# Hand-scheduled five-engine ViT block (patch embedding, 16-head attention, fp8 feed-forward) with all semaphores and PSUM banks placed by hand

A Trainium2 kernel in raw Bass, reviewed for correctness before it was run.

## The reference

~~~python
import numpy as np
import jax
import jax.numpy as jnp
def _softmax(x, axis=-1):
    return jax.nn.softmax(x, axis=axis)
def _gelu(x):
    return jax.nn.gelu(x, approximate=True)
def _silu(x):
    return jax.nn.silu(x)
def _sigmoid(x):
    return jax.nn.sigmoid(x)
def _layernorm(x, axis=-1, eps=1e-05):
    m = jnp.mean(x, axis=axis, keepdims=True)
    v = jnp.var(x, axis=axis, keepdims=True)
    return (x - m) / jnp.sqrt(v + eps)
def _scatter_add(tgt, idx, src, axis=0):
    return tgt.at[idx].add(src)
def _segment_sum(src, seg, n):
    return jax.ops.segment_sum(src, seg, n)
kernel_name = 'mk_vit_tower_cls_d1_tok_img1024_r4_c936fc'
def setup_inputs(seed: int=0):
    np.random.seed(seed)
    _w = jnp.asarray
    def _rec_inputs():
        import jax
        import jax.numpy as jnp
        _rk = jax.random.key(seed)
        x = -0.000356955 + 1 * jax.random.normal(jax.random.fold_in(_rk, 1), (16, 3, 112, 112), jnp.float32)
        cls_tok = 0.02 * jax.random.normal(jax.random.fold_in(_rk, 5), (1, 1, 256), jnp.float32)
        return (x, cls_tok)
    x, cls_tok = _rec_inputs()
    def _L0_tok_setup():
        import jax, jax.numpy as jnp
        import numpy as np
        PH, PW = (16, 16)
        key = jax.random.key(seed)
        k1, k2 = jax.random.split(key)
        B, C, H, W_ = (128, 3, 224, 224)
        embed_dim = 256
        patch_dim = C * PH * PW
        x = jax.random.normal(k1, (B, C, H, W_), dtype=jnp.float32)
        W = jax.random.normal(k2, (embed_dim, patch_dim), dtype=jnp.float32) * 0.02
        b = jnp.zeros((embed_dim,), dtype=jnp.float32)
        return {'x': x, 'W': W, 'b': b}
    _L0_tok_all = _L0_tok_setup()
    _L0_tok_in = {k: v for k, v in _L0_tok_all.items() if k in ('W', 'b')}
    del _L0_tok_all
    def _L0_attn_setup():
        import math
        import jax, jax.numpy as jnp
        import numpy as np
        HEADS = 16
        key = jax.random.key(seed)
        k1, k2, k3, k4, k5 = jax.random.split(key, 5)
        B, S, D = (2, 512, 256)
        return {'x': jax.random.normal(k1, (B, S, D), dtype=jnp.float32), 'Wqkv': jax.random.normal(k2, (3 * D, D), dtype=jnp.float32) * (1.0 / math.sqrt(D)), 'bqkv': jax.random.normal(k3, (3 * D,), dtype=jnp.float32) * 0.02, 'Wo': jax.random.normal(k4, (D, D), dtype=jnp.float32) * (1.0 / math.sqrt(D)), 'bo': jax.random.normal(k5, (D,), dtype=jnp.float32) * 0.02}
    _L0_attn_all = _L0_attn_setup()
    _L0_attn_in = {k: v for k, v in _L0_attn_all.items() if k in ('Wqkv', 'bqkv', 'Wo', 'bo')}
    del _L0_attn_all
    def _L0_ffn_setup():
        import jax, jax.numpy as jnp
        import numpy as np
        EXP_W, MAN_W = (4, 3)
        EXP_MAC, MAN_MAC = (5, 10)
        B, S, D = (8, 512, 256)
        H = 4 * D
        def float_quantize(x, exp, man):
            bias = 2 ** (exp - 1) - 1
            min_exp = 1 - bias
            max_val = (2.0 - 2.0 ** (-man)) * 2.0 ** bias
            ax = jnp.abs(x)
            e = jnp.floor(jnp.log2(jnp.where(ax > 0, ax, 1.0)))
            e = jnp.maximum(e, float(min_exp))
            scale = jnp.exp2(e - man)
            q = jnp.round(x / scale) * scale
            q = jnp.where(jnp.abs(q) > max_val, jnp.sign(x) * jnp.inf, q)
            return jnp.where(ax == 0, x, q)
        key = jax.random.key(seed)
        k = jax.random.split(key, 5)
        return {'x': jax.random.normal(k[0], (B, S, D), dtype=jnp.float32), 'w1': jax.random.normal(k[1], (H, D), dtype=jnp.float32) * 0.02, 'b1': jax.random.normal(k[2], (H,), dtype=jnp.float32) * 0.02, 'w2': jax.random.normal(k[3], (D, H), dtype=jnp.float32) * 0.02, 'b2': jax.random.normal(k[4], (D,), dtype=jnp.float32) * 0.02}
    _L0_ffn_all = _L0_ffn_setup()
    _L0_ffn_in = {k: v for k, v in _L0_ffn_all.items() if k in ('w1', 'b1', 'w2', 'b2')}
    del _L0_ffn_all
    return {'x': x, 'cls_tok': cls_tok, 'L0_tok_W': _L0_tok_in['W'], 'L0_tok_b': _L0_tok_in['b'], 'L0_attn_Wqkv': _L0_attn_in['Wqkv'], 'L0_attn_bqkv': _L0_attn_in['bqkv'], 'L0_attn_Wo': _L0_attn_in['Wo'], 'L0_attn_bo': _L0_attn_in['bo'], 'L0_ffn_w1': _L0_ffn_in['w1'], 'L0_ffn_b1': _L0_ffn_in['b1'], 'L0_ffn_w2': _L0_ffn_in['w2'], 'L0_ffn_b2': _L0_ffn_in['b2']}
def reference(x, cls_tok, L0_tok_W, L0_tok_b, L0_attn_Wqkv, L0_attn_bqkv, L0_attn_Wo, L0_attn_bo, L0_ffn_w1, L0_ffn_b1, L0_ffn_w2, L0_ffn_b2):
    import jax
    import jax.numpy as jnp
    def _L0_tok_ref(x, W, b):
        import jax, jax.numpy as jnp
        import numpy as np
        PH, PW = (16, 16)
        B, C, H, Wd = x.shape
        nh, nw = (H // PH, Wd // PW)
        p = x.reshape(B, C, nh, PH, nw, PW).transpose(0, 2, 4, 1, 3, 5)
        p = p.reshape(B, nh * nw, C * PH * PW)
        return jnp.einsum('bnp,dp->bnd', p, W) + b
    def _L0_attn_ref(x, Wqkv, bqkv, Wo, bo):
        import math
        import jax, jax.numpy as jnp
        import numpy as np
        HEADS = 16
        B, S, D = x.shape
        H = HEADS
        hd = D // H
        qkv = x @ Wqkv.T + bqkv
        qkv = qkv.reshape(B, H, S, 3 * hd)
        q, k, v = jnp.split(qkv, 3, axis=-1)
        scores = jnp.einsum('bhsd,bhtd->bhst', q, k) * (1.0 / math.sqrt(hd))
        attn = jax.nn.softmax(scores, axis=-1)
        vals = jnp.einsum('bhst,bhtd->bhsd', attn, v)
        vals = vals.reshape(B, S, D)
        return vals @ Wo.T + bo
    def _L0_ffn_ref(x, w1, b1, w2, b2):
        import jax, jax.numpy as jnp
        import numpy as np
        EXP_W, MAN_W = (4, 3)
        EXP_MAC, MAN_MAC = (5, 10)
        B, S, D = (8, 512, 256)
        H = 4 * D
        def float_quantize(x, exp, man):
            bias = 2 ** (exp - 1) - 1
            min_exp = 1 - bias
            max_val = (2.0 - 2.0 ** (-man)) * 2.0 ** bias
            ax = jnp.abs(x)
            e = jnp.floor(jnp.log2(jnp.where(ax > 0, ax, 1.0)))
            e = jnp.maximum(e, float(min_exp))
            scale = jnp.exp2(e - man)
            q = jnp.round(x / scale) * scale
            q = jnp.where(jnp.abs(q) > max_val, jnp.sign(x) * jnp.inf, q)
            return jnp.where(ax == 0, x, q)
        h = jax.nn.relu(jnp.einsum('bsd,hd->bsh', x, w1) + b1)
        hq = float_quantize(h, EXP_W, MAN_W)
        wq = float_quantize(w2, EXP_W, MAN_W)
        bq = float_quantize(b2, EXP_MAC, MAN_MAC)
        out = jnp.einsum('bsh,dh->bsd', hq, wq) + bq
        out = float_quantize(out, EXP_MAC, MAN_MAC)
        return out
    h = _L0_tok_ref(x, L0_tok_W, L0_tok_b)
    h = jnp.concatenate([jnp.broadcast_to(cls_tok, (h.shape[0], 1, h.shape[2])), h], axis=1)
    h = h + _L0_attn_ref(_layernorm(h, axis=-1), L0_attn_Wqkv, L0_attn_bqkv, L0_attn_Wo, L0_attn_bo)
    h = h + _L0_ffn_ref(_layernorm(h, axis=-1), L0_ffn_w1, L0_ffn_b1, L0_ffn_w2, L0_ffn_b2)
    return h
_drawn_inputs = setup_inputs
def setup_inputs(seed=0):
    import zlib
    import numpy as np
    out = dict(_drawn_inputs(seed))
    spreads = {'L0_tok_b': (0.0, 0.1)}
    factors = {'L0_attn_bqkv': 3.516, 'L0_ffn_b1': 3.585}
    for name, (base, spread) in spreads.items():
        noise = np.random.default_rng([zlib.crc32(name.encode()), seed]).standard_normal(out[name].shape)
        drawn = base * np.exp(spread * noise) if base else spread * noise
        out[name] = jnp.asarray(drawn.astype(out[name].dtype))
    for name, factor in factors.items():
        out[name] = (out[name] * factor).astype(out[name].dtype)
    return out
~~~

## The kernel

A first version; none has passed the check yet.

The kernel computes the whole transformer layer for 16 images as eight tiles of 100 tokens, pipelined across PE, DVE, ACT and Pool with explicit semaphores. Each tile is split into four 25-token groups, one per 32-partition quadrant, so that the reference's unpermuted reshape of QKV into heads becomes DVE 32x32 transposes and each quadrant holds exactly eight heads. Softmax denominators come from a column of ones beside V. The feed-forward's second product runs in native fp8, with fp16 rounding of its output, to reproduce the reference's float quantisation.

~~~python
from contextlib import ExitStack
import concourse.bass as bass
from concourse import mybir
ALU = mybir.AluOpType
ACT = mybir.ActivationFunctionType
AX_X = mybir.AxisListType.X
F32 = mybir.dt.float32
F16 = mybir.dt.float16
F8 = mybir.dt.float8e4
P = 128
IMAGES, TOKENS, D = 16, 50, 256
TILE = 2 * TOKENS
TILES = IMAGES * TOKENS // TILE
PATCH_DIM = 768
KP = PATCH_DIM // P
KD = D // P
HEADS, HD = 16, 16
CHUNK = 3 * HD
QKV = HEADS * CHUNK
QUADS, QTOK = 4, 25
ROWS = QTOK * HEADS
QH = ROWS // TOKENS
SLOT = 64
LEAD = SLOT - TOKENS
FF = 4 * D
KF = FF // P
HALF = TILES // 2
EPS = 1e-5
SCALE = float(HD) ** -0.5
BIASES = D + QKV + D + D
def build(nc, xt, wt, wqkvt, wot, w1t, w2t, b1t, bias_rows, constants, out):
    with ExitStack() as ctx:
        def sb(name, shape, dt=F32):
            return ctx.enter_context(nc.sbuf_tensor(name, shape, dt))
        def sem(name):
            return ctx.enter_context(nc.semaphore(name))
        x_sb = sb("x_sb", [P, TILES, KP, TILE])
        w_sb = sb("w_sb", [P, KP, D])
        wqkv_sb = sb("wqkv_sb", [P, KD, QKV])
        wo_sb = sb("wo_sb", [P, KD, D])
        w1_sb = sb("w1_sb", [P, KD, FF])
        w2_sb = sb("w2_sb", [P, KF, D])
        w2_q = sb("w2_q", [P, KF, D], F8)
        b1_sb = sb("b1_sb", [P, KF])
        rows_sb = sb("rows_sb", [2, BIASES])
        const_sb = sb("const_sb", [P, 3 * P])
        ident = const_sb[:, 0:P]
        pick_cls = const_sb[0:2, P:P + TILE]
        pick_row0 = const_sb[0:2, 2 * P:3 * P]
        tok_add = sb("tok_add", [TILE, D])
        bqkv_sb = sb("bqkv_sb", [P, QKV])
        bo_sb = sb("bo_sb", [TILE, D])
        b2_q = sb("b2_q", [TILE, D], F16)
        minus_half = sb("minus_half", [TILE, 1])
        h0 = sb("h0", [TILE, 2, D])
        h0_bo = sb("h0_bo", [TILE, TILES, D])
        h1 = sb("h1", [TILE, TILES, D])
        stats = sb("stats", [TILE, 2, 2, 6])
        mv = sb("mv", [TILE, 2, 2, 2])
        var_eps = sb("var_eps", [TILE, 2, 2])
        rstd = sb("rstd", [TILE, 2, 2])
        xn = sb("xn", [TILE, 2, D])
        xn2 = sb("xn2", [TILE, 2, D])
        xnT = sb("xnT", [P, 2, KD, QUADS, 32])
        qkv_sb = sb("qkv_sb", [P, 2, QKV])
        qT = sb("qT", [P, 2, 512])
        kT = sb("kT", [P, 2, LEAD + 512])
        v_sb = sb("v_sb", [P, 2, 16, 32])
        shifted = sb("shifted", [P, 2, QH // 2, 2 * TOKENS])
        probs = sb("probs", [P, 2, QH // 2, P])
        probsT = sb("probsT", [P, 2, QH, TOKENS])
        att = sb("att", [P, 2, HEADS, 32])
        rsum = sb("rsum", [P, 2, HEADS])
        rmax = sb("rmax", [P, 2, QH])
        vals = sb("vals", [P, 2, HEADS, HD])
        valsT = sb("valsT", [P, 2, KD, QUADS, QTOK])
        xn2T = sb("xn2T", [P, KD, TILES, TILE])
        hq = sb("hq", [P, 2, KF, HALF, TILE], F8)
        ff16 = sb("ff16", [TILE, 2, D], F16)
        out_sb = sb("out_sb", [TILE, TILES, D])
        psum = ctx.enter_context(nc.psum_tensor("psum", [P, 8, 512], F32))
        p_scores = psum[:, 0:2, :].rearrange("p b (g s) -> p b g s", s=SLOT)
        p_vT = psum[:, 2, :]
        p_proj = psum[0:TILE, 3, 0:D]
        p_probsT = psum[:, 2:4, :]
        p_patch = psum[0:TILE, 4, 0:D]
        p_att = psum[:, 4, :]
        p_wide = psum[:, 5:7, :]
        p_turn1 = psum[:, 5, 0:KD * TILE]
        p_turn2 = psum[:, 6, 0:KD * TILE]
        p_valsT = psum[:, 7, 0:KD * P]
        p_ff2 = psum[0:TILE, 0:2, 0:D]
        x_in = [sem(f"x_in{t}") for t in range(TILES)]
        w_in = sem("w_in")
        wqkv_in = sem("wqkv_in")
        wo_in = sem("wo_in")
        w1_in = sem("w1_in")
        w2_in = sem("w2_in")
        const_in = sem("const_in")
        b1_in = sem("b1_in")
        out_stored = sem("out_stored")
        pe_bias = sem("pe_bias")
        pe_patch = sem("pe_patch")
        pe_turn1 = sem("pe_turn1")
        pe_qkv = sem("pe_qkv")
        pe_vT = sem("pe_vT")
        pe_scores = sem("pe_scores")
        pe_probsT = sem("pe_probsT")
        pe_att0 = sem("pe_att0")
        pe_att = sem("pe_att")
        pe_valsT = sem("pe_valsT")
        pe_proj = sem("pe_proj")
        pe_turn2 = sem("pe_turn2")
        pe_ff1 = sem("pe_ff1")
        pe_ff2 = sem("pe_ff2")
        dve_init = sem("dve_init")
        dve_bias = sem("dve_bias")
        h0_done = sem("h0_done")
        stats1_done = sem("stats1_done")
        mv1_done = sem("mv1_done")
        xn_done = sem("xn_done")
        qkv_done = sem("qkv_done")
        qT_done = sem("qT_done")
        kT_done = sem("kT_done")
        max_done = sem("max_done")
        shifted_done = sem("shifted_done")
        att_turned = sem("att_turned")
        rsum_done = sem("rsum_done")
        vals_done = sem("vals_done")
        h1_done = sem("h1_done")
        stats2_done = sem("stats2_done")
        mv2_done = sem("mv2_done")
        xn2_done = sem("xn2_done")
        ff16_done = sem("ff16_done")
        xnT_done = sem("xnT_done")
        v_done = sem("v_done")
        probs_done = sem("probs_done")
        probsT_done = sem("probsT_done")
        valsT_done = sem("valsT_done")
        xn2T_done = sem("xn2T_done")
        hq_done = sem("hq_done")
        pool_init = sem("pool_init")
        w2q_done = sem("w2q_done")
        eps1_done = sem("eps1_done")
        rstd1_done = sem("rstd1_done")
        h0bo_done = sem("h0bo_done")
        eps2_done = sem("eps2_done")
        rstd2_done = sem("rstd2_done")
        out_done = sem("out_done")
        ff1_at = {5: [(0, 0), (0, 1), (0, 2)], 6: [(0, 3), (0, 4), (0, 5)], 7: [(0, 6), (0, 7)]}
        ff1_before = [sum(len(v) for i, v in ff1_at.items() if i < at) for at in range(TILES + 1)]
        ff1_order = [(h, m) for h in range(2) for m in range(KF)]
        block = ctx.enter_context(nc.Block())
        @block.sync
        def _(sp):
            sp.dma_start(const_sb[:, :], constants).then_inc(const_in, 16)
            sp.dma_start(rows_sb[:, :], bias_rows).then_inc(const_in, 16)
            sp.dma_start(w_sb[:, :, :], wt).then_inc(w_in, 16)
            sp.dma_start(x_sb[:, 0], xt[0]).then_inc(x_in[0], 16)
            sp.dma_start(x_sb[:, 1], xt[1]).then_inc(x_in[1], 16)
            sp.dma_start(wqkv_sb[:, :, :], wqkvt).then_inc(wqkv_in, 16)
            sp.dma_start(x_sb[:, 2], xt[2]).then_inc(x_in[2], 16)
            sp.dma_start(wo_sb[:, :, :], wot).then_inc(wo_in, 16)
            for t in range(3, TILES):
                sp.dma_start(x_sb[:, t], xt[t]).then_inc(x_in[t], 16)
            sp.dma_start(b1_sb[:, :], b1t).then_inc(b1_in, 16)
            sp.dma_start(w1_sb[:, :, :], w1t).then_inc(w1_in, 16)
            sp.dma_start(w2_sb[:, :, :], w2t).then_inc(w2_in, 16)
            for t in range(TILES):
                sp.wait_ge(out_done, t + 1)
                sp.dma_start(out[t * TILE:(t + 1) * TILE, :], out_sb[:, t]).then_inc(out_stored, 16)
            sp.wait_ge(out_stored, 16 * TILES)
        @block.tensor
        def _(pe):
            def bias():
                pe.wait_ge(const_in, 32)
                a, b, c = D, D + QKV, D + QKV + D
                pe.matmul(psum[0:TILE, 2, 0:D], pick_cls, rows_sb[:, 0:a], start=True, stop=True)
                pe.matmul(psum[0:TILE, 2, D:2 * D], pick_row0[:, 0:TILE], rows_sb[:, b:c], start=True, stop=True)
                pe.matmul(psum[0:TILE, 3, 0:D], pick_row0[:, 0:TILE], rows_sb[:, c:c + D], start=True, stop=True)
                for n in range(2):
                    last = pe.matmul(p_wide[:, n, 0:QKV // 2], pick_row0,
                                     rows_sb[:, a + n * QKV // 2:a + (n + 1) * QKV // 2], start=True, stop=True)
                last.then_inc(pe_bias, 1)
            def patch(t):
                if t == 0:
                    pe.wait_ge(w_in, 16)
                pe.wait_ge(x_in[t], 16)
                if t == 0:
                    pe.wait_ge(dve_init, 1)
                else:
                    pe.wait_ge(h0_done, t)
                if t >= 3:
                    pe.wait_ge(att_turned, t - 2)
                for k in range(KP):
                    last = pe.matmul(p_patch, x_sb[:, t, k, :], w_sb[:, k, :], start=(k == 0), stop=(k == KP - 1))
                last.then_inc(pe_patch, 1)
            def turn1(t):
                pe.wait_ge(xn_done, t + 1)
                if t == 0:
                    pe.wait_ge(dve_bias, 1)
                else:
                    pe.wait_ge(qkv_done, t)
                for k in range(KD):
                    last = pe.transpose(p_turn1[:, k * TILE:(k + 1) * TILE], xn[:, t % 2, k * P:(k + 1) * P],
                                        ident[0:TILE, 0:TILE])
                last.then_inc(pe_turn1, 1)
            def qkv(t):
                if t == 0:
                    pe.wait_ge(wqkv_in, 16)
                pe.wait_ge(xnT_done, t + 1)
                if t >= 3:
                    pe.wait_ge(xn2T_done, t - 2)
                if t >= 1 and ff1_before[t - 1]:
                    pe.wait_ge(hq_done, ff1_before[t - 1])
                for n in range(2):
                    for k in range(KD):
                        last = pe.matmul(p_wide[:, n, 0:QKV // 2], xnT[:, t % 2, k].rearrange("p j n -> p (j n)"),
                                         wqkv_sb[:, k, n * QKV // 2:(n + 1) * QKV // 2],
                                         start=(k == 0), stop=(k == KD - 1))
                last.then_inc(pe_qkv, 1)
            def scores(t):
                pe.wait_ge(kT_done, t + 1)
                if t == 0:
                    pe.wait_ge(dve_init, 1)
                if t >= 1:
                    pe.wait_ge(shifted_done, 2 * t)
                for b in range(2):
                    for g in range(QH):
                        for a in range(2):
                            j = 2 * b + a
                            head = slice(TOKENS * g, TOKENS * (g + 1))
                            last = pe.matmul(p_scores[64 * a:64 * a + TOKENS, b, g, 0:TOKENS],
                                             qT[32 * j:32 * j + HD, t % 2, head],
                                             kT[32 * j:32 * j + HD, t % 2, LEAD + TOKENS * g:LEAD + TOKENS * (g + 1)], start=True, stop=True)
                    last.then_inc(pe_scores, 1)
            def turn_v(t):
                if t >= 1:
                    pe.wait_ge(probsT_done, 2 * t - 1)
                else:
                    pe.wait_ge(dve_bias, 1)
                for i in range(QH // 2):
                    pair = kT[:, t % 2, 2 * TOKENS * i:2 * TOKENS * i + P]
                    last = pe.transpose(p_vT[:, i * P:(i + 1) * P], pair, ident)
                last.then_inc(pe_vT, 1)
            def turn_probs(t):
                pe.wait_ge(v_done, t + 1)
                for b in range(2):
                    if b and t >= 1:
                        pe.wait_ge(h1_done, t)
                    pe.wait_ge(probs_done, 2 * t + b + 1)
                    for i in range(QH // 2):
                        last = pe.transpose(p_probsT[:, b, i * P:(i + 1) * P], probs[:, b, i, :], ident)
                    last.then_inc(pe_probsT, 1)
            def attend(t):
                pe.wait_ge(v_done, t + 1)
                pe.wait_ge(probsT_done, 2 * t + 2)
                if t >= 1:
                    pe.wait_ge(att_turned, t)
                pe.wait_ge(h0_done, min(TILES, t + 3))
                for odd in range(2):
                    if odd:
                        pe.wait_ge(pe_att0, t + 1)
                    for i in range(QH // 2):
                        for j in range(QUADS):
                            g = 2 * i + odd
                            rows = slice(64, 64 + TOKENS) if odd else slice(0, 64)
                            last = pe.matmul(p_att[32 * j:32 * j + 32, TOKENS * g:TOKENS * (g + 1)],
                                             v_sb[rows, t % 2, QUADS * i + j, :],
                                             probsT[rows, j // 2, 2 * i + j % 2, :], start=True, stop=True)
                    last.then_inc(pe_att if odd else pe_att0, 1)
            def turn_vals(t):
                pe.wait_ge(vals_done, t + 1)
                if t >= 1:
                    pe.wait_ge(valsT_done, t)
                for k in range(KD):
                    heads = vals[:, t % 2, 8 * k:8 * k + 8, :].rearrange("p c d -> p (c d)")
                    last = pe.transpose(p_valsT[:, k * P:(k + 1) * P], heads, ident)
                last.then_inc(pe_valsT, 1)
            def project(t):
                if t == 0:
                    pe.wait_ge(wo_in, 16)
                    pe.wait_ge(dve_bias, 1)
                pe.wait_ge(valsT_done, t + 1)
                pe.wait_ge(probsT_done, 2 * t + 2)
                for k in range(KD):
                    last = pe.matmul(p_proj, valsT[:, t % 2, k].rearrange("p j n -> p (j n)"), wo_sb[:, k, :],
                                     start=(k == 0), stop=(k == KD - 1))
                last.then_inc(pe_proj, 1)
            def turn2(t):
                pe.wait_ge(xn2_done, t + 1)
                pe.wait_ge(qkv_done, min(TILES, t + 3))
                if ff1_before[t + 1]:
                    pe.wait_ge(hq_done, ff1_before[t + 1])
                for k in range(KD):
                    last = pe.transpose(p_turn2[:, k * TILE:(k + 1) * TILE], xn2[:, t % 2, k * P:(k + 1) * P],
                                        ident[0:TILE, 0:TILE])
                last.then_inc(pe_turn2, 1)
            def ff1(h, m):
                n = ff1_order.index((h, m))
                at = TILES if h else [i for i in ff1_at if (h, m) in ff1_at[i]][0]
                pe.wait_ge(w1_in, 16)
                pe.wait_ge(xnT_done, min(TILES, at + 3))
                pe.wait_ge(xn2T_done, at)
                if n >= 2:
                    pe.wait_ge(hq_done, n - 1)
                for k in range(KD):
                    last = pe.matmul(p_wide[:, n % 2, 0:HALF * TILE], w1_sb[:, k, m * P:(m + 1) * P],
                                     xn2T[:, k, HALF * h:HALF * (h + 1)].rearrange("p t n -> p (t n)"),
                                     start=(k == 0), stop=(k == KD - 1))
                last.then_inc(pe_ff1, 1)
            def ff2(t):
                pe.wait_ge(w2q_done, 1)
                pe.wait_ge(hq_done, KF * (t // HALF + 1))
                pe.wait_ge(shifted_done, 2 * TILES)
                if t >= 2:
                    pe.wait_ge(ff16_done, t - 1)
                for k in range(KF):
                    last = pe.matmul(p_ff2[:, t % 2], hq[:, t // HALF, k, t % HALF, :], w2_q[:, k, :],
                                     start=(k == 0), stop=(k == KF - 1))
                last.then_inc(pe_ff2, 1)
            bias()
            patch(0)
            patch(1)
            turn1(0)
            qkv(0)
            turn1(1)
            for i in range(TILES):
                scores(i)
                if i >= 1:
                    turn_vals(i - 1)
                turn_v(i)
                if i + 2 < TILES:
                    patch(i + 2)
                if i >= 1:
                    project(i - 1)
                if i + 1 < TILES:
                    qkv(i + 1)
                turn_probs(i)
                attend(i)
                if i + 2 < TILES:
                    turn1(i + 2)
                if i >= 1:
                    turn2(i - 1)
                for h, m in ff1_at.get(i, []):
                    ff1(h, m)
            ff2(0)
            turn_vals(TILES - 1)
            project(TILES - 1)
            for t in range(1, HALF):
                ff2(t)
            turn2(TILES - 1)
            for m in range(KF):
                ff1(1, m)
            for t in range(HALF, TILES):
                ff2(t)
        @block.vector
        def _(dve):
            dve.memset(psum[:, 0:2, :].rearrange("p b n -> p (b n)"), 0.0)
            dve.memset(p_att, 1.0).then_inc(dve_init, 1)
            def bias():
                dve.wait_ge(pe_bias, 1)
                dve.tensor_copy(tok_add[:, :], psum[0:TILE, 2, 0:D])
                dve.tensor_copy(bo_sb[:, :], psum[0:TILE, 2, D:2 * D])
                dve.tensor_copy(b2_q[:, :], psum[0:TILE, 3, 0:D])
                dve.tensor_copy(bqkv_sb[:, :].rearrange("p (n c) -> p n c", n=2),
                                p_wide[:, :, 0:QKV // 2]).then_inc(dve_bias, 1)
                dve.wait_ge(dve_bias, 1)
            def add_tokens(t):
                dve.wait_ge(pe_patch, t + 1)
                if t >= 2:
                    dve.wait_ge(h0bo_done, t - 1)
                dve.tensor_tensor(h0[:, t % 2], p_patch, tok_add[:, :], ALU.add).then_inc(h0_done, 1)
                dve.wait_ge(h0_done, t + 1)
                if t >= 2:
                    dve.wait_ge(rstd1_done, t - 1)
                dve.bn_stats(stats[:, 0, t % 2], h0[:, t % 2]).then_inc(stats1_done, 1)
                dve.wait_ge(stats1_done, t + 1)
                dve.bn_aggr(mv[:, 0, t % 2], stats[:, 0, t % 2]).then_inc(mv1_done, 1)
            def normalise1(t):
                dve.wait_ge(rstd1_done, t + 1)
                if t >= 2:
                    dve.wait_ge(pe_turn1, t - 1)
                dve.tensor_scalar(xn[:, t % 2], h0[:, t % 2], mv[:, 0, t % 2, 0:1], rstd[:, 0, t % 2:t % 2 + 1],
                                  ALU.subtract, ALU.mult).then_inc(xn_done, 1)
            def turn_qk(t):
                dve.wait_ge(pe_qkv, t + 1)
                if t >= 2:
                    dve.wait_ge(kT_done, t - 1)
                slot = qkv_sb[:, t % 2]
                dve.tensor_tensor(slot.rearrange("p (n c) -> p n c", n=2), p_wide[:, :, 0:QKV // 2],
                                  bqkv_sb[:, :].rearrange("p (n c) -> p n c", n=2), ALU.add).then_inc(qkv_done, 1)
                dve.wait_ge(qkv_done, t + 1)
                if t >= 2:
                    dve.wait_ge(pe_scores, 2 * (t - 1))
                    dve.wait_ge(pe_vT, t - 1)
                by_chunk = slot.rearrange("p (c e) -> p c e", e=CHUNK)
                dve.transpose(qT[:, t % 2].rearrange("p (n c) -> p c n", c=HEADS),
                              by_chunk[:, :, 0:32]).then_inc(qT_done, 1)
                dve.transpose(kT[:, t % 2, LEAD:].rearrange("p (n c) -> p c n", c=HEADS),
                              by_chunk[:, :, HD:HD + 32]).then_inc(kT_done, 1)
            def shift(t, b):
                n = 2 * t + b
                dve.wait_ge(pe_scores, n + 1)
                if n >= 2:
                    dve.wait_ge(shifted_done, n - 1)
                    dve.wait_ge(probs_done, n - 1)
                s = p_scores[:, b, :, 0:TOKENS]
                dve.reduce_max(rmax[:, b], s, AX_X).then_inc(max_done, 1)
                dve.wait_ge(max_done, n + 1)
                m = rmax[:, b, :].unsqueeze(2).to_broadcast([P, QH, TOKENS])
                dve.tensor_tensor(shifted[:, b].rearrange("p i (g s) -> p (i g) s", s=TOKENS), s, m, ALU.subtract).then_inc(shifted_done, 1)
            def divide(t):
                dve.wait_ge(pe_att, t + 1)
                if t >= 2:
                    dve.wait_ge(vals_done, t - 1)
                    dve.wait_ge(pe_valsT, t - 1)
                dve.transpose(att[:, t % 2], p_att.rearrange("p (n c) -> p c n", c=HEADS)).then_inc(att_turned, 1)
                dve.wait_ge(att_turned, t + 1)
                dve.reciprocal(rsum[:, t % 2], att[:, t % 2, :, HD]).then_inc(rsum_done, 1)
                dve.wait_ge(rsum_done, t + 1)
                r = rsum[:, t % 2, :].unsqueeze(2).to_broadcast([P, HEADS, HD])
                dve.tensor_tensor(vals[:, t % 2], att[:, t % 2, :, 0:HD], r, ALU.mult).then_inc(vals_done, 1)
            def add_attention(t):
                dve.wait_ge(pe_proj, t + 1)
                dve.wait_ge(h0bo_done, t + 1)
                dve.tensor_tensor(h1[:, t], p_proj, h0_bo[:, t], ALU.add).then_inc(h1_done, 1)
                dve.wait_ge(h1_done, t + 1)
                if t >= 2:
                    dve.wait_ge(rstd2_done, t - 1)
                dve.bn_stats(stats[:, 1, t % 2], h1[:, t]).then_inc(stats2_done, 1)
                dve.wait_ge(stats2_done, t + 1)
                dve.bn_aggr(mv[:, 1, t % 2], stats[:, 1, t % 2]).then_inc(mv2_done, 1)
            def normalise2(t):
                dve.wait_ge(rstd2_done, t + 1)
                if t >= 2:
                    dve.wait_ge(pe_turn2, t - 1)
                dve.tensor_scalar(xn2[:, t % 2], h1[:, t], mv[:, 1, t % 2, 0:1], rstd[:, 1, t % 2:t % 2 + 1],
                                  ALU.subtract, ALU.mult).then_inc(xn2_done, 1)
            def round_out(t):
                dve.wait_ge(pe_ff2, t + 1)
                if t >= 2:
                    dve.wait_ge(out_done, t - 1)
                dve.tensor_tensor(ff16[:, t % 2], p_ff2[:, t % 2], b2_q[:, :], ALU.add).then_inc(ff16_done, 1)
            bias()
            add_tokens(0)
            normalise1(0)
            add_tokens(1)
            normalise1(1)
            turn_qk(0)
            for i in range(TILES):
                if i >= 1:
                    divide(i - 1)
                shift(i, 0)
                shift(i, 1)
                if i >= 1:
                    add_attention(i - 1)
                if i + 2 < TILES:
                    add_tokens(i + 2)
                if i + 1 < TILES:
                    turn_qk(i + 1)
                if i >= 1:
                    normalise2(i - 1)
                if i + 2 < TILES:
                    normalise1(i + 2)
            divide(TILES - 1)
            round_out(0)
            add_attention(TILES - 1)
            round_out(1)
            normalise2(TILES - 1)
            for t in range(2, TILES):
                round_out(t)
        @block.scalar
        def _(act):
            def copy_turned1(t):
                act.wait_ge(pe_turn1, t + 1)
                if t == 0:
                    act.wait_ge(pool_init, 2)
                if t >= 2:
                    act.wait_ge(pe_qkv, t - 1)
                act.activation(xnT[:, t % 2, :, :, 0:QTOK],
                               p_turn1.rearrange("p (k j n) -> p k j n", k=KD, n=QTOK),
                               ACT.Copy).then_inc(xnT_done, 1)
            def copy_v(t):
                act.wait_ge(pe_vT, t + 1)
                if t == 0:
                    act.wait_ge(pool_init, 3)
                if t >= 2:
                    act.wait_ge(pe_att, t - 1)
                act.activation(v_sb[:, t % 2, :, 0:HD], p_vT.rearrange("p (u e) -> p u e", e=32)[:, :, HD:32],
                               ACT.Copy).then_inc(v_done, 1)
            def exponentials(t, b):
                n = 2 * t + b
                act.wait_ge(shifted_done, n + 1)
                if n >= 2:
                    act.wait_ge(pe_probsT, n - 1)
                act.activation(probs[:, b, :, LEAD:LEAD + 2 * TOKENS], shifted[:, b], ACT.Exp, scale=SCALE).then_inc(probs_done, 1)
            def copy_probs(t, b):
                n = 2 * t + b
                act.wait_ge(pe_probsT, n + 1)
                if t >= 1:
                    act.wait_ge(pe_att, t)
                act.activation(probsT[:, b], p_probsT[:, b, :].rearrange("p (g s) -> p g s", s=SLOT)[:, :, 0:TOKENS],
                               ACT.Copy).then_inc(probsT_done, 1)
            def copy_vals(t):
                act.wait_ge(pe_valsT, t + 1)
                if t >= 2:
                    act.wait_ge(pe_proj, t - 1)
                turned = p_valsT.rearrange("p (k j n) -> p (k j) n", k=KD, n=32)[:, :, 0:QTOK]
                act.activation(valsT[:, t % 2].rearrange("p k j n -> p (k j) n"), turned,
                               ACT.Copy).then_inc(valsT_done, 1)
            def copy_turned2(t):
                act.wait_ge(pe_turn2, t + 1)
                act.activation(xn2T[:, :, t], p_turn2.rearrange("p (k n) -> p k n", k=KD), ACT.Copy).then_inc(xn2T_done, 1)
            def relu(h, m):
                n = ff1_order.index((h, m))
                if n == 0:
                    act.wait_ge(b1_in, 16)
                act.wait_ge(pe_ff1, n + 1)
                act.activation(hq[:, h, m].rearrange("p t n -> p (t n)"), p_wide[:, n % 2, 0:HALF * TILE], ACT.Relu,
                               bias=b1_sb[:, m:m + 1], saturate=False).then_inc(hq_done, 1)
            copy_turned1(0)
            copy_turned1(1)
            for i in range(TILES):
                if i >= 1:
                    copy_vals(i - 1)
                copy_v(i)
                exponentials(i, 0)
                exponentials(i, 1)
                copy_probs(i, 0)
                copy_probs(i, 1)
                if i + 2 < TILES:
                    copy_turned1(i + 2)
                if i >= 1:
                    copy_turned2(i - 1)
                for h, m in ff1_at.get(i, []):
                    relu(h, m)
            copy_vals(TILES - 1)
            copy_turned2(TILES - 1)
            for m in range(KF):
                relu(1, m)
        @block.gpsimd
        def _(pool):
            pool.memset(minus_half[:, :], -0.5)
            pool.memset(v_sb[:, :, :, :], 0.0).then_inc(pool_init, 1)
            pool.memset(xnT[:, :, :, :, :], 0.0)
            pool.memset(kT[:, :, 0:LEAD], 0.0)
            pool.memset(probs[:, :, :, :], 0.0).then_inc(pool_init, 1)
            pool.wait_ge(pool_init, 2)
            pool.memset(v_sb[:, :, :, HD:HD + 1], 1.0).then_inc(pool_init, 1)
            def rstd_of(norm, t, mv_done, eps_done, rstd_done):
                pool.wait_ge(mv_done, t + 1)
                pool.tensor_scalar(var_eps[:, norm, t % 2:t % 2 + 1], mv[:, norm, t % 2, 1:2], EPS, 0.0,
                                   ALU.add, ALU.add).then_inc(eps_done, 1)
                pool.wait_ge(eps_done, t + 1)
                pool.tensor_tensor(rstd[:, norm, t % 2:t % 2 + 1], var_eps[:, norm, t % 2:t % 2 + 1],
                                   minus_half[:, :], ALU.pow).then_inc(rstd_done, 1)
            def norm1(t):
                if t >= 2:
                    pool.wait_ge(xn_done, t - 1)
                rstd_of(0, t, mv1_done, eps1_done, rstd1_done)
                if t == 0:
                    pool.wait_ge(dve_bias, 1)
                pool.tensor_tensor(h0_bo[:, t], h0[:, t % 2], bo_sb[:, :], ALU.add).then_inc(h0bo_done, 1)
            def norm2(t):
                if t >= 2:
                    pool.wait_ge(xn2_done, t - 1)
                rstd_of(1, t, mv2_done, eps2_done, rstd2_done)
            def finish(t):
                pool.wait_ge(ff16_done, t + 1)
                pool.tensor_tensor(out_sb[:, t], ff16[:, t % 2], h1[:, t], ALU.add).then_inc(out_done, 1)
            norm1(0)
            norm1(1)
            for i in range(TILES):
                if i == 3:
                    pool.wait_ge(w2_in, 16)
                    pool.tensor_copy(w2_q[:, :, :], w2_sb[:, :, :], saturate=False).then_inc(w2q_done, 1)
                if i >= 1:
                    norm2(i - 1)
                if i + 2 < TILES:
                    norm1(i + 2)
            finish(0)
            norm2(TILES - 1)
            for t in range(1, TILES):
                finish(t)
def kernel(x, cls_tok, L0_tok_W, L0_tok_b, L0_attn_Wqkv, L0_attn_bqkv, L0_attn_Wo, L0_attn_bo,
           L0_ffn_w1, L0_ffn_b1, L0_ffn_w2, L0_ffn_b2):
    import numpy as np
    import concourse.bacc as bacc
    from concourse.bass_utils import run_bass_kernel_spmd as run
    def blocks(w):
        w = np.asarray(w)
        return np.ascontiguousarray(w.reshape(-1, P, w.shape[1]).transpose(1, 0, 2))
    side = np.asarray(x).shape[2] // 16
    cols = np.zeros((PATCH_DIM, IMAGES, TOKENS), np.float32)
    cols[:, :, 1:] = (np.asarray(x).reshape(IMAGES, 3, side, 16, side, 16).transpose(1, 3, 5, 0, 2, 4)
                      .reshape(PATCH_DIM, IMAGES, TOKENS - 1))
    rows = np.zeros((2, BIASES), np.float32)
    rows[0] = np.concatenate([np.asarray(cls_tok).reshape(-1), np.asarray(L0_attn_bqkv),
                              np.asarray(L0_attn_bo), np.asarray(L0_ffn_b2)])
    rows[1, 0:D] = np.asarray(L0_tok_b)
    constants = np.zeros((P, 3 * P), np.float32)
    constants[:, 0:P] = np.eye(P)
    constants[0, P:P + TILE:TOKENS] = 1
    constants[1, P:P + TILE] = 1
    constants[1, P:P + TILE:TOKENS] = 0
    constants[0, 2 * P:] = 1
    arrays = {
        "xt": np.ascontiguousarray(cols.reshape(KP, P, TILES, TILE).transpose(2, 1, 0, 3)),
        "wt": blocks(np.asarray(L0_tok_W).T),
        "wqkvt": blocks(np.asarray(L0_attn_Wqkv).T),
        "wot": blocks(np.asarray(L0_attn_Wo).T),
        "w1t": blocks(np.asarray(L0_ffn_w1).T),
        "w2t": blocks(np.asarray(L0_ffn_w2).T),
        "b1t": np.ascontiguousarray(np.asarray(L0_ffn_b1).reshape(KF, P).T),
        "bias_rows": rows,
        "constants": constants,
    }
    nc = bacc.Bacc("TRN2", target_bir_lowering=False, num_devices=1)
    args = [nc.dram_tensor(f"in_{n}", a.shape, F32, kind="ExternalInput").ap() for n, a in arrays.items()]
    out = nc.dram_tensor("out_0", (IMAGES * TOKENS, D), F32, kind="ExternalOutput").ap()
    build(nc, *args, out)
    r = run(nc, [{f"in_{n}": a for n, a in arrays.items()}], core_ids=[0])
    return r.results[0]["out_0"].reshape(IMAGES, TOKENS, D)
~~~

## The check

The check is the build for the chip, then a run in the instruction-level simulator with its race detector on. The run must end, and the outputs must be finite and agree with the reference within bounds. The ways it can end:

A. it passes
B. a data race: two accesses to the same memory (SBUF, PSUM or DRAM) that nothing orders, a PSUM bank conflict among them
C. a semaphore race: a wait that different increments can meet, or an increment or clear that is not ordered with a wait and can change what the wait sees
D. deadlock or hang: instructions wait on each other for ever, whether the build finds the cycle, the simulator stops, or the run times out
E. NaN or inf turns up in an output or on the way
F. wrong values: finite, but they differ from the reference by more than the check allows
G. a read of memory that was never written or still holds another tile's data, or an access out of bounds
H. the build refuses the kernel: no space, an operand or instruction that the hardware rules do not allow, or a check of the builder such as low-precision accumulation
I. the chip stops the program with an error

## The review, before the run

**Layout.** `qT[32j+e, 16n+c]` holds chunk row 16n+c of group j. A group has 400 rows, which is eight heads of 50, and this matches `reshape(B, H, S, 3*hd)`. With `LEAD` = 14, the slice `kT[..., 100i:100i+128]` puts head 2i on rows 14..63 and head 2i+1 on rows 64..113. These are the columns `exponentials` fills in `probs`. Its last column is 427 of 526. Biases, weight blocks and patch columns index correctly.

**Unwritten bytes.**
- Score partitions 50..63 and 114..127 are read by `shift`, and the DVE memset zeroes them first.
- `p_att` columns 400..511 keep 1.0, because `patch` writes only columns 0..255. The padding rows therefore divide by 1.
- `kT`'s lead, `xnT`'s padding, `probs`' margins and `v_sb` come from Pool. ACT waits `pool_init` 2 and 3, and PE inherits that order through `xnT_done` and `v_done`.

**PSUM banks.**
- Banks 0/1: `scores` waits `shifted_done, 2 * t`, and `ff2` waits 16 and then `ff16_done, t - 1`.
- Bank 2: `turn_v` waits `probsT_done, 2 * t - 1`, and `turn_probs` waits `v_done`.
- Bank 3: `project` waits `probsT_done, 2 * t + 2`, and the second half of `turn_probs` waits `h1_done, t`.
- Bank 4: `patch(i+2)` waits `att_turned` ≥ i, and `attend(i)` waits `h0_done` ≥ min(8, i+3).
- Banks 5/6 (most shared): `qkv(7)` needs `turn1(7)` copied (`xnT_done` 8), `turn2(4)` copied (`xn2T_done` 5) and three relus (`ff1_before[6]` = 3). All three are waited for. `turn2(6)` has no `qkv(8)` to cover `turn2(5)`, but `ff1` in trip 6 waits `xn2T_done, 6`. `turn2(7)` waits eight relus.
- Bank 7: `turn_vals` waits `valsT_done, t`.

**Row tiles.** The Trainium skill's PSUM page says that TensorE writes from different row tiles into one bank and quadrant collide. In `scores`, groups 2b and 2b+1 write different quadrant pairs of bank b. In `attend`, even heads use rows 0..63 and odd heads use rows 64 up, into the same quadrants. `pe.wait_ge(pe_att0, t + 1)` separates them.

**Written bits.** No two accumulation groups are open in one bank. Every group starts with `start=True`.

**SBUF reuse.** Each two-slot buffer waits for its reader of two uses earlier: `pe_qkv, t - 1` for `xnT`; `pe_scores` and `pe_vT` for `qT`/`kT`; `probs_done, n - 1` for `shifted`; `pe_probsT, n - 1` for `probs`; `h0bo_done, t - 1` for `h0`; `out_done, t - 1` for `ff16`. `probsT` is single per half and waits `pe_att, t`. `normalise1(t-2)` also reads `h0`. It is ordered before `add_tokens(t)` by `xn_done`, `turn1`, `qkv` and `pe_scores`. DVE and Pool chains wait on their own producers (`max_done`, `rsum_done`, `eps_done`).

**Deadlock.** In trip i every wait points to an earlier trip or to an earlier point of the same trip. `attend(i)` needs `add_tokens(i+2)`, whose `patch` is already issued. In the tail, `ff2(3)` needs `round_out(1)`, which DVE places before `normalise2(7)`. Pool runs `finish(0)` before `norm2(7)`, and `ff16` 0 comes before `add_attention(7)`.

**Semaphores.** Shared DMA counters are waited only at their totals, 32 and 128.

**Space and operands.** SBUF use is about 149 KB per partition. Matmul N is at most 400. Matmul operand partitions agree, with starts at 0/32/64/96. No DVE instruction takes two PSUM inputs.

**Numerics.** Scores are shifted by the row maximum. Feed-forward activations are of order 1, far under 240. fp8 and fp16 rounding each happen once, as in the reference.

**Least trusted.** The builder's acceptance of `dve.transpose` on fp32 three-dimensional strided operands, `ALU.pow` on Pool, and `saturate=False`. Nothing in the code shows them wrong.

Chances: A 72%, B 6%, C 1%, D 2%, E 2%, F 6%, G 2%, H 8%, I 1%.

Forecast: A

## The result

The version passed the check.

## Why

No earlier try and no run with a part left out is shown. The pass shows that the whole works in the simulator. Which line carries which order is read from the code, and every slip below is not run.

**Bank 4 (patch embedding and attention).** In trip i, PE issues `patch(i + 2)` and then `attend(i)` into the same bank. DVE reads the patch result in `add_tokens(i + 2)`, after `shift` and `add_attention`. No other wait ahead of `attend` reaches that far, so `pe.wait_ge(h0_done, min(TILES, t + 3))` is the guard. The `min` matters: `h0_done` ends at 8, and a bare `t + 3` would ask for 9 at t = 6 and hang.

**Bank 3 (projection and turned probabilities).** `project(t - 1)` fills it and `add_attention(t - 1)` reads it. Later in the same trip the second half of `turn_probs(t)` overwrites it. The `probs_done` count it needs comes from ACT's `exponentials`, which wait only as far as `shift`, and DVE runs `shift` before `add_attention`. Only `pe.wait_ge(h1_done, t)` orders the read before the overwrite.

**Bank 4, row tiles.** Even heads contract rows 0..63 and odd heads rows 64..113, into the same quadrants. The Trainium skill's PSUM page says such writes collide. `pe.wait_ge(pe_att0, t + 1)` makes the second set wait for the first.

**Banks 5/6.** Within the feed-forward, `pe.wait_ge(hq_done, n - 1)` keeps matmul n off the bank that relu n - 2 still reads. Without it, `(0, 2)` could write bank 5 under `relu(0, 0)`.

Several other waits there have a second cover. Before `qkv(7)`, for example, `project(5)` waits `valsT_done` 6. ACT signals that after the three relus of trip 5, so `hq_done` 3 already holds. Dropping such a line may change nothing.

**Bytes no matmul writes.** Scores fill partitions 0..49 and 64..113 only, while `shift` reads all 128. The first DVE memset puts zeros in the rest. The memset of `p_att` to 1.0 makes the padding rows divide by 1, since `attend` writes columns 0..399 and `patch` 0..255. Without either memset, `shift` or `divide` would read unwritten PSUM, which the simulator fills with NaN.

**Zero margin in `probs`.** For i ≥ 1, the first 14 rows that an even head contracts hold the last 14 keys of head 2i - 1. Columns 0..13 of `probs` stay zero, so they add nothing. Exponentials starting at the wrong column would mix heads and give wrong finite values.

**Head layout.** A 25-token group has 400 rows (of 48 in QKV, of 16 in the attention output), which is eight heads of 50. On the way back, column 16n + c of `p_att` is token n, chunk c. That is the reference's plain reshape in both directions.

**Rounding.** `hq` and `w2_q` are rounded to fp8 once, with `saturate=False`. The bias and the summed output are rounded to fp16 once each. These are the reference's steps.

The pass also settles that the build accepts the strided fp32 `dve.transpose`, `ALU.pow` on Pool and `saturate=False`. The margin to the error bound is not settled: neither the bound nor the error is printed. A small fp32 difference ahead of the fp8 rounding can move an element by a whole fp8 step, and how often that happens is not shown.

## On a chip

For two engines in one bank and quadrant, the Trainium skill's PSUM page says the hardware neither arbitrates nor stalls but raises an error and may return wrong data. The pass leaves open how closely the chip's `ACT.Exp`, Pool's `ALU.pow` and the fp8 casts match the simulator; nothing shown tests that.

## The review in hindsight

The forecast was right. The deciding step was counting the shared banks trip by trip: `qkv(7)` against `xnT_done` 8, `xn2T_done` 5 and three relus, and then noticing that `turn2(6)` has no `qkv(8)` ahead of it and finding the cover in the `ff1` of trip 6. Finding `pe_att0` as the separator of the row tiles closed the other place that looked like a conflict.

There are three gaps. The list of two-slot buffers is incomplete; it leaves out `stats`, `mv` and `rstd` among others. These three are safe: `rstd1_done, t - 1` and `rstd2_done, t - 1` guard `mv` against Pool and, through the `mv1_done` and `mv2_done` that Pool waits for, cover `stats`, and `xn_done, t - 1` and `xn2_done, t - 1` guard `rstd`.

The sentence "In trip i every wait points to an earlier trip or to an earlier point of the same trip" is stated for all engines, but only `attend(i)` and the tail are worked out. It holds when PE, DVE, ACT and Pool are walked side by side.

The review also does not separate waits that are the only guard, such as `h1_done, t` in `turn_probs`, from waits already implied by ACT's order.

The doubt about operand acceptance was fair. No line of the code could close it, and the build did.

## What to carry to other kernels

Where one PSUM bank serves several stages, list its writers in the issuing engine's order, and for each overwrite find the wait that proves the previous reader has finished, including the first and last trips, where a covering stage is missing. Check every clamped count such as `min(TILES, t + 3)` against the total number of increments. When an output tile is smaller than the region read back, find the line that fills the remainder. Matmuls of one tiling mode from different row tiles into one bank and quadrant need a wait or an explicit drain between them.
